# AdaLN layer with spiking WKV mixing, causal attention and top-two experts

A Trainium2 kernel in raw Bass, and a series of changes to it. Each change is traced through the code, then its result is given.

The kernel first runs a spiking WKV stage per batch: matmuls on the tensor engine, exponentials on scalar, and decay scans on vector whose quotient fills `row_all`, followed by a membrane recurrence over `T // U` turns. A software-pipelined loop, `iterations(run)`, then overlaps the front of batch `k + 2`, the attention of batch `k` in four quads of four heads, and the back of batch `k - 1`. Q and K are split into bf16 terms that pass through DRAM into `q_stack` and `k_stack`, and scores and outputs live in `S_ps`, `T_ps`, `O_ps` and `M_ps`. A last phase routes tokens and runs the expert matmuls. Every engine has its own instruction stream, and named semaphores with explicit counts order the engines against each other and, where the kernel asks for it, instructions of one engine.

## The inputs

The reference program's inputs, by name, type and shape:

~~~text
L0_attn_x: float32 [16, 512, 128]
L0_attn_W_r: float32 [128, 128]
L0_attn_b_r: float32 [128]
L0_attn_W_k: float32 [128, 128]
L0_attn_b_k: float32 [128]
L0_attn_W_v: float32 [128, 128]
L0_attn_b_v: float32 [128]
L0_attn_W_td: float32 [128, 128]
L0_attn_b_td: float32 [128]
L0_attn_global_decay: float32 [128]
L0_ffn_ln1_w: float32 [128]
L0_ffn_c_attn_w: float32 [128, 384]
L0_ffn_c_proj_w: float32 [128, 128]
L0_ffn_ln2_w: float32 [128]
L0_ffn_router_w: float32 [128, 8]
L0_ffn_w1: float32 [128, 2048]
L0_ffn_w2: float32 [2048, 128]
L0_c: float32 [16, 128]
L0_wmod: float32 [128, 768]
~~~

## The kernel

This version passes the check below. Parts that the changes do not touch are left out, as marked.

~~~python
import math
import concourse.bass as bass
from concourse import mybir
from contextlib import ExitStack
FP32 = mybir.dt.float32
BF16 = mybir.dt.bfloat16
ALU = mybir.AluOpType
ACT = mybir.ActivationFunctionType
AX = mybir.AxisListType
THRESH = 0.05
BETA = 0.3
WKV_EPS = 1e-6
LN_EPS = 1e-5
GATE_MIN = 0.25
MASKED = -3.0e38
def adaln_spiking_moe_layer(nc, x, W_r, b_r, W_k, b_k, W_v, b_v, W_td, b_td, global_decay, ln1_w, c_attn_w,
                            c_proj_w, ln2_w, router_w, w1, w2, c, wmod, out):
    B, T, D = x.shape
    P = 128
    NT = T // P
    HEADS, HD = 16, 8
    QUADS = 4
    HQ = HEADS // QUADS
    E = router_w.shape[1]
    F = w1.shape[1] // E
    FH = F // P
    SCORES = P * NT * (NT + 1) // 2
    NBLK = NT * (NT + 1) // 2
    TERMS = 6
    SPLIT = 3
    PROD = TERMS * HD
    SHIFT = 96
    U = 32
    Q_AT = {3: 0, 2: 512, 0: 896, 1: 1024}
    K_AT = {0: 0, 1: 512, 3: 896, 2: 1024}
    mod_rows = nc.dram_tensor("mod_rows", [B, 3, D], FP32).ap()
    mid = nc.dram_tensor("mid", [B, P, NT, D], FP32).ap()
    q_terms = [nc.dram_tensor(f"q_terms{i}", [D, TERMS, T], BF16).ap() for i in range(2)]
    k_terms = [nc.dram_tensor(f"k_terms{i}", [D, TERMS, T], BF16).ap() for i in range(2)]
# ... lines 40 to 42 left out
    with ctx:
        def sb(name, shape, dt=FP32):
            return ctx.enter_context(nc.sbuf_tensor(name, shape, dt))
        def pb(name, shape):
            return ctx.enter_context(nc.psum_tensor(name, shape, FP32))
        sems = {}
        def sem(name):
            if name not in sems:
                sems[name] = ctx.enter_context(nc.semaphore(name))
            return sems[name]
        def wait(eng, name, value):
            if not isinstance(value, int) or value > 0:
                eng.wait_ge(sem(name), value)
        def wait_apart(eng, name, value):
            wait(eng, name, value)
            if not isinstance(value, int):
                eng.wait_ge(sem("consts"), 1)
        def ds(b):
            return slice(b, b + 1) if isinstance(b, int) else bass.ds(b, 1)
        def dram(ap, b):
            return ap[ds(b)].rearrange("o p i d -> (o p) i d")
        row_all = sb("row_all", [P, B, T])
        logits_all = sb("logits_all", [P, B, NT, E])
        ident = sb("ident", [P, P])
# ... lines 67 to 76 left out
        ARENA = 26 * 1024
        arena = sb("arena", [P, ARENA])
        def carver():
            at = [0]
            def take(n, dt=FP32):
                words = n if dt == FP32 else n // 2
                v = arena[:, at[0]:at[0] + words]
                at[0] += words
                assert at[0] <= ARENA, at[0]
                return v if dt == FP32 else v.bitcast(dt)
            return take
# ... lines 88 to 96 left out
        def two(n):
            return [take(n) for _ in range(2)]
# ... lines 99 to 112 left out
        NL = B * NT
# ... lines 114 to 125 left out
        def buf(name):
            return sb(name, [P, NT, D])
# ... lines 128 to 141 left out
        ln_rstd = [sb(f"ln_rstd{i}", [P, NT]) for i in range(3)]
        blkmax = [sb(f"blkmax{i}", [P, HQ, NBLK]) for i in range(2)]
        rowmax = [sb(f"rowmax{i}", [P, HQ, NT]) for i in range(2)]
        shift = [sb(f"shift{i}", [HQ * NT, 2, P], BF16) for i in range(2)]
        o_sb = sb("o_sb", [P, T])
        o_rec = sb("o_rec", [P, NT, HQ])
        m_in = f_fp[:, 0, 0:B * U].rearrange("p (b u) -> p b u", b=B)
        m_out = f_fp[:, 1, 0:B * U].rearrange("p (b u) -> p b u", b=B)
        m_tmp = b_gate[:, 0:B]
        S_ps = pb("S_ps", [P, 3 * 512])
        T_ps = pb("T_ps", [P, 3 * 512])
        O_ps = pb("O_ps", [P, 512])
        M_ps = pb("M_ps", [P, 512])
        M_tiles = M_ps[:, :].rearrange("p (i d) -> p i d", i=NT)
        def bcast(ap, shape):
            return ap.broadcast_to(shape)
        JOBS = [("o", 0, -2), ("max", 0, 1), ("spk", 0, 2), ("route", 0, -2),
# ... lines 159 to 161 left out
        READER = {"o": "y_made", "max": "shift_made", "spk": "x1_made", "route": "logits_made", "y": "yT_made",
                  "proj": "x2_made", "z1": "z1T_made", "q": "q_out", "k": "k_out", "v": "v_out", "z2": "z2T_made"}
        PER_QUAD = ("o", "max")
        def job_index(job, k):
            kind, _, lag = job
            n = QUADS * k + lag if kind in PER_QUAD else k + lag
            last = QUADS * B if kind in PER_QUAD else B
            return n if not isinstance(k, int) or 0 <= n < last else None
        def wait_M_free(eng, kind, u, k):
            at = next(i for i, j in enumerate(JOBS) if j[0] == kind and j[1] == u)
            back = 0
            while True:
# ... lines 174 to 179 left out
                if n is not None:
                    wait(eng, READER[JOBS[at][0]], n + 1)
                    return
        def there(b):
            return not isinstance(b, int) or 0 <= b < B
        def iterations(run):
            def program(eng):
                for k in range(-2, 2):
                    run(k, k % 2)
                with eng.Fori(1, B // 2 - 1) as i:
                    run(i * 2, 0)
                    run(i * 2 + 1, 1)
                for k in range(B - 2, B + 2):
                    run(k, k % 2)
            return program
        block = ctx.enter_context(nc.Block())
        @block.sync
        def _(sp):
# ... lines 198 to 200 left out
            for i, v in enumerate((b_r, b_k, b_v, b_td, global_decay, ln1_w, ln2_w)):
                sp.dma_start(cols[:, i:i + 1], v.rearrange("(p o) -> p o", o=1)).then_inc(sem("weights_in"), 16)
            sp.wait_ge(sem("rows_made"), 1)
            sp.dma_start(mod_rows, row_t[0:B]).then_inc(sem("rows_saved"), 16)
            sp.wait_ge(sem("rows_saved"), 16)
            def load_x(b, p):
                wait(sp, "xhat_a", b - 1)
                sp.dma_start(a_x[p], dram(x_v, b)).then_inc(sem(f"x_in{p}"), 16)
            load_x(0, 0)
            load_x(1, 1)
            with sp.Fori(1, B // 2) as i:
                load_x(i * 2, 0)
                load_x(i * 2 + 1, 1)
            def shift_rows(k, p, q):
                n = QUADS * k + q
                b, u, pp = k + q // QUADS, q % QUADS, (p + q // QUADS) % 2
                if there(b):
                    sp.wait_ge(sem("shift_made"), n + 1)
                    for r in range(2):
                        dst = q_stack[pp][SHIFT + r:SHIFT + r + 1, HQ * u:HQ * (u + 1), :]
                        sp.dma_start(dst.rearrange("o h (i t) -> o (h i) t", i=NT),
                                     shift[u % 2][:, r, :]).then_inc(sem(f"shift_in{u % 2}"), 16)
            def run(k, p):
                if there(k + 2):
                    load_front(k + 2)
                shift_rows(k, p, 1)
                if there(k + 1):
                    b, pp = k + 1, 1 - p
                    sp.wait_ge(sem("parts_made"), b + 1)
                    wait(sp, "stacks_in", 32 * (b - 1))
                    q1, q2, q3 = (f_parts[:, 0, i:i + 1, :] for i in range(3))
                    sp.dma_start(q_terms[pp][:, 0:3], bcast(q1, [D, 3, T])).then_inc(sem("terms_out"), 16)
                    sp.dma_start(q_terms[pp][:, 3:5], bcast(q2, [D, 2, T])).then_inc(sem("terms_out"), 16)
                    sp.dma_start(q_terms[pp][:, 5:6], q3).then_inc(sem("terms_out"), 16)
                    sp.dma_start(k_terms[pp][:, 0:3], f_parts[:, 1, 0:3]).then_inc(sem("terms_out"), 16)
                    sp.dma_start(k_terms[pp][:, 3:5], f_parts[:, 1, 0:2]).then_inc(sem("terms_out"), 16)
                    sp.dma_start(k_terms[pp][:, 5:6], f_parts[:, 1, 0:1]).then_inc(sem("terms_out"), 16)
                    sp.wait_ge(sem("terms_out"), 96 * (b + 1))
                    wait(sp, "T_mm", HEADS * (b - 1))
                    if isinstance(b, int) and b < 2:
                        sp.wait_ge(sem("pads_set"), 1)
                    for stack, terms in ((q_stack[pp], q_terms[pp]), (k_stack[pp], k_terms[pp])):
                        sp.dma_start(stack[0:PROD], terms.rearrange("(h d) s t -> (d s) h t", d=HD)
                                     ).then_inc(sem("stacks_in"), 16)
                if there(k + 2):
                    sp.wait_ge(sem("x1_made"), k + 3)
                    sp.dma_start(dram(mid, k + 2), f_x1[:]).then_inc(sem("x1_saved"), 16)
                shift_rows(k, p, 2)
                if there(k - 1):
                    b = k - 1
                    wait(sp, "base_out", 16 * b)
                    sp.wait_ge(sem("x1_saved"), 16 * (b + 1))
                    sp.dma_start(b_x1[:], dram(mid, b)).then_inc(sem("x1_back"), 16)
                    sp.dma_start(b_gate[:], bcast(mod_rows[ds(b), 2, :], [P, D])).then_inc(sem("x1_back"), 16)
                shift_rows(k, p, 3)
                shift_rows(k, p, 4)
                if there(k - 1):
                    sp.wait_ge(sem("base_made"), k)
                    sp.dma_start(dram(out_v, k - 1), b_x1[:]).then_inc(sem("base_out"), 16)
            def load_front(b):
                wait(sp, "x1_made", b)
                sp.dma_start(f_x[:], dram(x_v, b)).then_inc(sem("x_in_f"), 16)
                wait(sp, "h_made", b)
                sp.dma_start(f_mod[:], bcast(mod_rows[ds(b), 0:2, :], [P, 2, D])).then_inc(sem("x_in_f"), 16)
            iterations(run)(sp)
            sp.wait_ge(sem("base_out"), 16 * B)
            for dst, src in ((w1_sb, w1), (w2_sb, w2.rearrange("(f p) d -> p f d", p=P))):
                sp.wait_ge(sem("z2_kept"), B)
                sp.wait_ge(sem("pv_mm"), QUADS * B)
                sp.dma_start(dst, src).then_inc(sem("w12_in"), 16)
            with sp.Fori(0, B) as b:
                sp.dma_start(base_c, dram(out_v, b)).then_inc(sem("base_in"), 16)
                sp.dma_start(gate_c, bcast(mod_rows[ds(b), 2, :], [P, D])).then_inc(sem("base_in"), 16)
                sp.wait_ge(sem("out_made"), b + 1)
                sp.dma_start(dram(out_v, b), base_c).then_inc(sem("out_saved"), 16)
                sp.wait_ge(sem("out_saved"), b * 16 + 16)
        @block.gpsimd
        def _(pool):
            g = nc.gpsimd
            g.memset(ident[:], 0.0).then_inc(sem("id0"), 1)
            g.memset(half[:], -0.5).then_inc(sem("half_set"), 1)
            g.memset(m_tmp, 0.0)
            g.memset(causal[:], 0.0).then_inc(sem("id0"), 1)
            pool.wait_ge(sem("id0"), 2)
            g.affine_select(out=ident[:], in_=ident[:], compare_op=ALU.not_equal, fill=1.0, base=0,
                            pattern=[[-1, P]], channel_multiplier=1).then_inc(sem("id1"), 1)
            g.affine_select(out=causal[:], in_=causal[:], compare_op=ALU.is_ge, fill=MASKED, base=0,
                            pattern=[[-1, P]], channel_multiplier=1).then_inc(sem("id1"), 1)
            pool.wait_ge(sem("id1"), 2)
            g.tensor_copy(ident_h[:], ident[:]).then_inc(sem("consts"), 1)
            for v in v_aug:
                g.memset(v[:, :, :, HD:HD + 1], 1.0).then_inc(sem("ones_set"), 1)
            pool.wait_ge(sem("half_set"), 1)
            def rstd_a(b, p):
                pool.wait_ge(sem("var_a"), b + 1)
                g.tensor_tensor(a_rstd[p], a_var[p], half[:], ALU.pow).then_inc(sem("rstd_a"), 1)
            with pool.Fori(0, B // 2) as i:
                rstd_a(i * 2, 0)
                rstd_a(i * 2 + 1, 1)
            pool.wait_ge(sem("inp_a"), B)
            for t in q_stack + k_stack:
                g.memset(t[0:SHIFT].bitcast(FP32), 0.0)
            for t in k_stack:
                last = g.memset(t[SHIFT:SHIFT + 2], 1.0)
            last.then_inc(sem("pads_set"), 1)
            pool.wait_ge(sem("pads_set"), 1)
            def rstd(i, b):
                pool.wait_ge(sem(f"var{i}"), b + 1)
                g.tensor_tensor(ln_rstd[i][:], ln_var[i][:], half[:], ALU.pow).then_inc(sem(f"rstd{i}"), 1)
            def keep(src, b):
                return g.tensor_copy(row_all[:, ds(b), :].rearrange("p o t -> p (o t)"), src)
            def mask(k, p, u):
                if there(k):
                    wait_apart(pool, "exp_made", HEADS * k + HQ * (u + 1))
                    for i in range(NT):
                        v = probs[u % 2][:, :, K_AT[i]:K_AT[i] + P]
                        last = g.affine_select(out=v, in_=v, compare_op=ALU.is_ge, fill=0.0, base=0,
                                               pattern=[[0, HQ], [1, P]], channel_multiplier=-1)
                    last.then_inc(sem("masked"), 1)
            def run(k, p):
                if there(k + 2):
                    b = k + 2
                    rstd(0, b)
                    pool.wait_ge(sem("z_made"), b + 1)
                    pool.wait_ge(sem("x_in_f"), 32 * (b + 1))
                    g.tensor_tensor(f_h[:], f_z[:], bcast(f_mod[:, 1:2, :], [P, NT, D]), ALU.mult
                                    ).then_inc(sem("h_half"), 1)
                    pool.wait_ge(sem("h_half"), b + 1)
                    g.tensor_tensor(f_h[:], f_h[:], bcast(f_mod[:, 0:1, :], [P, NT, D]), ALU.add
                                    ).then_inc(sem("h_made"), 1)
                    wait_apart(pool, "h_made", b + 1)
                    keep(f_h[:].rearrange("p i d -> p (i d)"), b).then_inc(sem("h_kept"), 1)
                mask(k, p, 0)
                if there(k + 1):
                    b, pp = k + 1, 1 - p
                    pool.wait_ge(sem("v_out"), b + 1)
                    wait_apart(pool, "pv_mm", QUADS * (b - 1))
                    g.tensor_copy(v_aug[pp][:, :, :, 0:HD], f_v[:].rearrange("p i (h d) -> p i h d", h=HEADS)
                                  ).then_inc(sem("v_put"), 1)
                if there(k + 2):
                    rstd(1, k + 2)
                mask(k, p, 1)
                if there(k - 1):
# ... lines 344 to 346 left out
                if there(k - 1):
                    pool.wait_ge(sem("z2_made"), b + 1)
                    pool.wait_ge(sem("x1_back"), 32 * (b + 1))
                    g.tensor_tensor(b_x2[:], b_x2[:], bcast(b_gate[:].rearrange("p (o d) -> p o d", o=1), [P, NT, D]),
                                    ALU.mult).then_inc(sem("gated"), 1)
                    pool.wait_ge(sem("gated"), b + 1)
                    g.tensor_tensor(b_x1[:], b_x1[:], b_x2[:], ALU.add).then_inc(sem("base_made"), 1)
                mask(k, p, 3)
                if there(k + 2):
                    b = k + 2
                    wait(pool, "terms_out", 96 * b)
                    wait_apart(pool, "k_out", b + 1)
                    g.tensor_copy(f_parts[:, :, 0, :], f_fp[:]).then_inc(sem("split"), 1)
                    pool.wait_ge(sem("split"), 4 * b + 1)
                    g.tensor_tensor(f_fp[:], f_fp[:], f_parts[:, :, 0, :], ALU.subtract).then_inc(sem("split"), 1)
                    wait_apart(pool, "split", 4 * b + 2)
                    g.tensor_copy(f_parts[:, :, 1, :], f_fp[:]).then_inc(sem("split"), 1)
                    pool.wait_ge(sem("split"), 4 * b + 3)
                    g.tensor_tensor(f_parts[:, :, 2, :], f_fp[:], f_parts[:, :, 1, :], ALU.subtract
                                    ).then_inc(sem("split"), 1)
                    pool.wait_ge(sem("split"), 4 * b + 4)
                    pool.sem_inc(sem("parts_made"), 1)
                if there(k - 1):
                    wait_apart(pool, "z2T_made", k)
                    keep(b_z2T[:], k - 1).then_inc(sem("z2_kept"), 1)
            iterations(run)(pool)
        @block.tensor
        def _(pe):
            t = nc.tensor
            pe.wait_ge(sem("consts"), 1)
            pe.wait_ge(sem("weights_in"), 16 * 15)
            for i in range(3):
# ... lines 379 to 386 left out
            def spiking(b, p):
                R_ps = (S_ps, T_ps)[p]
                pe.wait_ge(sem("xhat_a"), b + 1)
                if not (isinstance(b, int) and b == 0):
                    pe.wait_ge(sem("hT_a"), b)
# ... lines 392 to 405 left out
            def scores(k, p, q, j):
# ... lines 407 to 410 left out
                if h == 0:
                    pe.wait_ge(sem("stacks_in"), 32 * (b + 1))
                wait(pe, "blk_made", HEADS * b + h)
                for i in range(NT):
                    at = Q_AT[i]
# ... lines 416 to 419 left out
            def shifted(k, p, u, j):
                if not there(k):
                    return
                h = HQ * u + j
                if j == 0:
                    n = QUADS * k + u
                    pe.wait_ge(sem(f"shift_in{u % 2}"), (n - u % 2) * 16 + 32)
                wait(pe, "exp_made", HEADS * k + h)
                for i in range(NT):
                    last = t.matmul(T_ps[:, K_AT[i]:K_AT[i] + T - P * i], k_stack[p][0:SHIFT + 2, h, P * i:P * (i + 1)],
                                    q_stack[p][0:SHIFT + 2, h, P * i:T], start=True, stop=True)
                last.then_inc(sem("T_mm"), 1)
            def values(k, p, q):
                b, u, pp = k + q // QUADS, q % QUADS, (p + q // QUADS) % 2
                if not there(b):
                    return
                n = QUADS * k + q
                if u == 0:
                    pe.wait_ge(sem("v_put"), b + 1)
                pe.wait_ge(sem("masked"), n + 1)
                wait(pe, "o_out", n)
                for i in range(NT):
                    for j in range(HQ):
                        last = t.matmul(O_ps[32 * j:32 * j + HD + 1, P * i:T], v_aug[pp][:, i, HQ * u + j, :],
                                        probs[u % 2][:, j, K_AT[i]:K_AT[i] + T - P * i],
                                        start=(i == 0), stop=(i == NT - 1))
                last.then_inc(sem("pv_mm"), 1)
            def transposes(kind, k, u, ready, count, src, done, n=NT):
                if job_index(next(j for j in JOBS if j[0] == kind and j[1] == u), k) is None:
                    return
                pe.wait_ge(sem(ready), count)
                wait_M_free(pe, kind, u, k)
                for i in range(n):
                    last = t.transpose(M_ps[:, i * P:(i + 1) * P], src(i), ident[:])
                last.then_inc(sem(done), 1)
            def run(k, p):
                for u in range(QUADS):
                    for j in range(HQ):
# ... lines 458 to 470 left out
                        if (u, j) == (0, 3) and there(k - 2):
                            pe.wait_ge(sem("z2T_made"), k - 1)
                            wait_M_free(pe, "route", u, k)
                            for i in range(NT):
                                last = t.matmul(M_ps[:, i * E:(i + 1) * E], b_z2T[:, i * P:(i + 1) * P], wrout[:],
                                                start=True, stop=True)
                            last.then_inc(sem("route_mm"), 1)
                        if (u, j) == (1, 2):
                            transposes("y", k, u, "y_made", QUADS * k, lambda i: b_y[:, i, :], "y_tr")
# ... lines 480 to 498 left out
                                                    wqkv[:, 2 * D:3 * D], start=True, stop=True)
                                last.then_inc(sem("v_mm"), 1)
                            transposes("z2", k, u, "z2_made", k, lambda i: b_z2[:, i, :], "z2_tr")
                    values(k, p, u - 1)
            iterations(run)(pe)
            pe.wait_ge(sem("w12_in"), 32)
            pe.wait_ge(sem("w1_scaled"), 1)
            pe.wait_ge(sem("z2_kept"), B)
            pe.sem_inc(sem("down_mm"), 2)
            with pe.Fori(0, B) as b:
                for e in range(E):
                    H_ps, Y_ps, n = (S_ps, T_ps)[e % 2], (O_ps, M_ps)[e % 2], b * E + e
                    pe.wait_ge(sem("gelu_made"), n + 1)
# ... lines 512 to 523 left out
        def _(act):
# ... lines 525 to 530 left out
            def spiking(b, p):
                R_ps = (S_ps, T_ps)[p]
                act.wait_ge(sem("xT_a"), b + 1)
                wait(act, "rkv_a", b - 1)
                col = lambda i: mod_cm[:, i, ds(b)]
                a.activation(a_hT[p], M_ps[:, :], ACT.Identity, bias=col(0), scale=col(1)).then_inc(sem("hT_a"), 1)
                act.wait_ge(sem("rkv_a"), b + 1)
                wait(act, "inp_a", b - 1)
                a.activation(a_er[p], R_ps[:, 0:T], ACT.Exp, bias=BR, scale=-1.0)
                a.activation(a_ek[p], R_ps[:, T:2 * T], ACT.Exp, bias=BK).then_inc(sem("ek_a"), 1)
# ... lines 541 to 545 left out
            def run(k, p):
                for u in range(QUADS):
                    for j in range(HQ):
                        if there(k):
                            h = HQ * u + j
                            if j == 0:
                                wait(act, "pv_mm", QUADS * k + u - 1)
                            act.wait_ge(sem("T_mm"), HEADS * k + h + 1)
                            a.activation(probs[u % 2][:, j, :], T_ps[:, 0:SCORES], ACT.Exp).then_inc(sem("exp_made"), 1)
                        n = QUADS * k + u + 1
                        if j == 1 and job_index(("max", u, u + 1), k) is not None:
                            act.wait_ge(sem("max_tr"), n + 1)
                            v = (u + 1) % 2
                            wait(act, f"shift_in{v}", (n - v) * 16)
                            a.mul(shift[v][:, 0, :], M_ps[0:HQ * NT, 0:P], -1.0).then_inc(sem("shift_hi"), 1)
                        if (u, j) == (1, 2) and there(k - 1):
                            act.wait_ge(sem("y_tr"), k)
# ... lines 563 to 573 left out
                        if (u, j) == (3, 3):
# ... lines 575 to 578 left out
                            if there(k - 1):
                                act.wait_ge(sem("z2_tr"), k)
                                wait(act, "route_mm", k - 1)
                                wait(act, "z2_kept", k - 1)
                                a.copy(b_z2T[:], M_ps[:, :]).then_inc(sem("z2T_made"), 1)
                    n = QUADS * k + u - 1
                    if job_index(("o", 0, u - 1), k) is not None:
                        act.wait_ge(sem("pv_mm"), n + 1)
                        wait(act, "o_tr", n)
                        a.copy(o_sb[:], O_ps[:, :]).then_inc(sem("o_out"), 1)
# ... lines 589 to 600 left out
        def _(dve):
            v = nc.vector
            n_setup = [0]
            def link(ins):
                n_setup[0] += 1
                ins.then_inc(sem("setup_dve"), 1)
                dve.wait_ge(sem("setup_dve"), n_setup[0])
# ... lines 608 to 612 left out
            link(v.reciprocal(silu_t[:, 0, :], silu_t[:, 1, :]))
            v.tensor_tensor(silu_c, M_ps[:, 0:B], silu_t[:, 0, :], ALU.mult).then_inc(sem("silu_made"), 1)
            dve.wait_ge(sem("mod_mm"), 1)
            def gate(dst, src, t1, t2):
                link(v.tensor_scalar(t1, src, 0.0, 2.0, ALU.is_ge, ALU.mult))
                link(v.scalar_tensor_tensor(t2, t1, -1.0, src, ALU.add, ALU.mult))
                link(v.tensor_scalar(t2, t2, GATE_MIN, None, ALU.max))
                link(v.scalar_tensor_tensor(dst, t1, -1.0, t2, ALU.add, ALU.mult))
# ... lines 621 to 631 left out
            link(v.tensor_scalar(wrout[:], wrout[:], LN2, None, ALU.mult))
            v.memset(O_ps[:, :], 0.0).then_inc(sem("setup_done"), 1)
            def stats(x_t, st, mv, var, name, n, count):
                for i in range(NT):
                    last = v.bn_stats(st[:, i, :], x_t[:, i, :])
                last.then_inc(sem(name + "_c"), 1)
                wait_apart(dve, name + "_c", 2 * n + 1)
                for i in range(NT):
                    last = v.bn_aggr(mv[:, i, :], st[:, i, :])
                last.then_inc(sem(name + "_c"), 1)
                dve.wait_ge(sem(name + "_c"), 2 * n + 2)
                v.tensor_scalar_add(var, mv[:, :, 1], LN_EPS).then_inc(sem(name), 1)
            def normalise(dst, x_t, mv, rstd):
                for i in range(NT):
                    last = v.tensor_scalar(dst[:, i, :], x_t[:, i, :], mv[:, i, 0:1], rstd[:, i:i + 1],
                                           ALU.subtract, ALU.mult)
                return last
            def stats_a(b, p):
                half_b = b // 2 if isinstance(b, int) else None
                dve.wait_ge(sem(f"x_in{p}"), (b - p) * 8 + 16)
                wait(dve, "rstd_a", b - 1)
                stats(a_x[p], a_stats[p], a_mv[p], a_var[p], "var_a", b, None)
            def xhat_a(b, p):
                dve.wait_ge(sem("rstd_a"), b + 1)
                wait(dve, "xT_a", b - 1)
                normalise(a_xhat[p], a_x[p], a_mv[p], a_rstd[p]).then_inc(sem("xhat_a"), 1)
            def spiking(b, p, more=True):
                R_ps = (S_ps, T_ps)[p]
# ... lines 660 to 664 left out
                v.tensor_tensor_scan(a_sb, bcast(TD, [P, T]), a_ek[p], 0.0, ALU.mult, ALU.add
                                     ).then_inc(sem("wkv_a"), 1)
                v.tensor_scalar_add(a_er1, a_er[p], 1.0)
                dve.wait_ge(sem("kv_a"), b + 1)
                v.tensor_tensor_scan(a_sa, bcast(TD, [P, T]), a_kv, 0.0, ALU.mult, ALU.add).then_inc(sem("wkv_a"), 1)
                if more:
                    xhat_a(b + 1, 1 - p)
                dve.wait_ge(sem("wkv_a"), 5 * b + 1)
                v.scalar_tensor_tensor(a_den0, a_ek[p], GD, a_sb, ALU.mult, ALU.add).then_inc(sem("wkv_a"), 1)
                dve.wait_ge(sem("wkv_a"), 5 * b + 2)
                v.scalar_tensor_tensor(a_num, a_kv, GD, a_sa, ALU.mult, ALU.add)
                dve.wait_ge(sem("wkv_a"), 5 * b + 3)
                v.scalar_tensor_tensor(a_den, a_den0, WKV_EPS, a_er1, ALU.add, ALU.mult).then_inc(sem("wkv_a"), 1)
                dve.wait_ge(sem("wkv_a"), 5 * b + 4)
                v.reciprocal(a_rec, a_den).then_inc(sem("wkv_a"), 1)
                dve.wait_ge(sem("wkv_a"), 5 * b + 5)
                v.scalar_tensor_tensor(row_all[:, ds(b), :].rearrange("p o t -> p (o t)"), a_num, 1.0 / THRESH, a_rec,
                                       ALU.mult, ALU.mult).then_inc(sem("inp_a"), 1)
            stats_a(0, 0)
            xhat_a(0, 0)
            spiking(0, 0)
            spiking(1, 1)
# ... lines 687 to 689 left out
            spiking(B - 2, 0)
            spiking(B - 1, 1, more=False)
            dve.wait_ge(sem("inp_a"), B)
            v.memset(m_out[:, :, U - 1], 0.0).then_inc(sem("mem"), 1)
            with dve.Fori(0, T // U) as turn:
                done = turn * (2 * U + 2)
                wait_apart(dve, "mem", done + 1)
                v.tensor_copy(m_in, row_all[:, :, bass.ds(turn * U, U)]).then_inc(sem("mem"), 1)
                dve.wait_ge(sem("mem"), done + 2)
                for j in range(U):
                    prev = m_out[:, :, (j - 1) % U]
                    v.scalar_tensor_tensor(m_tmp, prev, 1.0, m_in[:, :, j], ALU.is_gt, ALU.subtract
                                           ).then_inc(sem("mem"), 1)
                    dve.wait_ge(sem("mem"), done + 2 * j + 3)
                    v.scalar_tensor_tensor(m_out[:, :, j], prev, BETA, m_tmp, ALU.mult, ALU.subtract
                                           ).then_inc(sem("mem"), 1)
                    (wait_apart if j == U - 1 else wait)(dve, "mem", done + 2 * j + 4)
                v.tensor_copy(row_all[:, :, bass.ds(turn * U, U)], m_out).then_inc(sem("mem"), 1)
            dve.wait_ge(sem("mem"), 1 + (T // U) * (2 * U + 2))
            def row(b):
                return row_all[:, ds(b), :].rearrange("p o t -> p (o t)")
            def run(k, p):
                if there(k + 2):
# ... lines 713 to 715 left out
                for u in range(QUADS):
                    s_b, s_u = k + (u + 2) // QUADS, (u + 2) % QUADS
                    for j in range(HQ):
                        if there(s_b):
                            dve.wait_ge(sem("S_mm"), HEADS * s_b + HQ * s_u + j + 1)
                            v.tensor_reduce(blkmax[u % 2][:, j, :],
                                            S_ps[:, 0:SCORES].rearrange("p (n t) -> p n t", n=NBLK), AX.X, ALU.max
                                            ).then_inc(sem("blk_made"), 1)
                        if j == 1:
                            if job_index(("o", u, u - 2), k) is not None:
# ... lines 726 to 733 left out
                                v.tensor_tensor(b_y[:, :, h0 * HD:(h0 + HQ) * HD].rearrange("p i (h d) -> p i h d", h=HQ),
                                                heads[:, :, :, 0:HD],
                                                bcast(o_rec[:].rearrange("p i (h o) -> p i h o", o=1), [P, NT, HQ, HD]),
                                                ALU.mult).then_inc(sem("y_made"), 1)
                            if job_index(("max", u, u + 1), k) is not None:
                                n = QUADS * k + u + 1
                                w = (u + 1) % 2
                                dve.wait_ge(sem("shift_hi"), n + 1)
                                v.scalar_tensor_tensor(shift[w][:, 1, :], M_ps[0:HQ * NT, 0:P], -1.0, shift[w][:, 0, :],
                                                       ALU.mult, ALU.subtract).then_inc(sem("shift_made"), 1)
                        if (u, j) == (0, 2) and there(k + 2):
                            b = k + 2
                            dve.wait_ge(sem("spk_tr"), b + 1)
                            dve.wait_ge(sem("x_in_f"), 32 * (b + 1))
                            wait(dve, "x1_saved", 16 * b)
                            v.tensor_tensor(f_x1[:], f_x[:], M_tiles, ALU.add).then_inc(sem("x1_made"), 1)
                            dve.wait_ge(sem("x1_made"), b + 1)
                            stats(f_x1, ln_stats[0], ln_mv[0], ln_var[0][:], "var0", b, None)
                        if (u, j) == (0, 3):
                            if there(k - 2):
                                wait_apart(dve, "route_mm", k - 1)
                                v.tensor_copy(logits_all[:, ds(k - 2), :, :].rearrange("p o i e -> p (o i e)"),
                                              M_ps[:, 0:NT * E]).then_inc(sem("logits_made"), 1)
                            if there(k + 2):
                                dve.wait_ge(sem("rstd0"), k + 3)
                                wait(dve, "z1_tr", k + 2)
                                normalise(f_z, f_x1, ln_mv[0], ln_rstd[0]).then_inc(sem("z_made"), 1)
                        if (u, j) == (1, 2) and there(k + 2):
                            dve.wait_ge(sem("h_made"), k + 3)
                            stats(f_h, ln_stats[1], ln_mv[1], ln_var[1][:], "var1", k + 2, None)
                        if (u, j) == (1, 3) and there(k + 2):
                            dve.wait_ge(sem("rstd1"), k + 3)
                            normalise(f_z, f_h, ln_mv[1], ln_rstd[1]).then_inc(sem("z1_made"), 1)
                        if (u, j) == (2, 0) and there(k - 1):
                            b = k - 1
                            dve.wait_ge(sem("proj_mm"), b + 1)
                            dve.wait_ge(sem("h_kept"), b + 1)
                            wait(dve, "base_made", b)
                            v.tensor_tensor(b_x2[:].rearrange("p i d -> p (i d)"), row(b), M_ps[:, :], ALU.add
                                            ).then_inc(sem("x2_made"), 1)
# ... lines 774 to 779 left out
                    if there(s_b):
                        n = QUADS * s_b + s_u
                        dve.wait_ge(sem("blk_made"), HQ * n + HQ)
                        wait(dve, "max_tr", n - 1)
                        bm, rm = blkmax[u % 2], rowmax[u % 2]
# ... lines 785 to 790 left out
            def chain(ins):
                n_route[0] += 1
                ins.then_inc(sem("routing"), 1)
                dve.wait_ge(sem("routing"), n_route[0])
# ... lines 795 to 797 left out
            def wide(col):
                return bcast(col.rearrange("p (n o) -> p n o", o=1), [P, NL, E])
# ... lines 800 to 803 left out
            def first_max(src, mx, first, onehot):
                chain(v.tensor_reduce(mx, src, AX.X, ALU.max))
                chain(v.tensor_tensor(r_eq, src, wide(mx), ALU.is_equal))
                chain(v.tensor_tensor(r_k, r_eq, places, ALU.mult))
                chain(v.tensor_reduce(first, r_k, AX.X, ALU.max))
                chain(v.tensor_tensor(onehot, places, wide(first), ALU.is_equal))
# ... lines 810 to 814 left out
            chain(v.tensor_scalar_add(r_s, r_e2, 1.0))
            chain(v.reciprocal(r_r1, r_s))
            chain(v.tensor_tensor(r_r2, r_r1, r_e2, ALU.mult))
            chain(v.tensor_tensor(r_eq, r_o1, wide(r_r1), ALU.mult))
            chain(v.tensor_tensor(r_k, r_o2, wide(r_r2), ALU.mult))
            chain(v.tensor_tensor(rw, r_eq, r_k, ALU.add))
            dve.wait_ge(sem("w12_in"), 32)
            v.tensor_scalar(w1_sb, w1_sb, LN2, None, ALU.mult).then_inc(sem("w1_scaled"), 1)
            dve.sem_inc(sem("acc_made"), 2)
            with dve.Fori(0, B) as b:
                v.tensor_copy(rw_b, rw[:, bass.ds(b * NT, NT), :]).then_inc(sem("rw_b"), 1)
                dve.wait_ge(sem("rw_b"), b + 1)
                for e in range(E):
                    Y_ps, n = (O_ps, M_ps)[e % 2], b * E + e
# ... lines 829 to 842 left out
                dve.wait_ge(sem("gated_c"), b + 1)
                v.tensor_tensor(base_c, base_c, acc, ALU.add).then_inc(sem("out_made"), 1)
_INS = ['x', 'W_r', 'b_r', 'W_k', 'b_k', 'W_v', 'b_v', 'W_td', 'b_td', 'global_decay']
_FFN = ['ln1_w', 'c_attn_w', 'c_proj_w', 'ln2_w', 'router_w', 'w1', 'w2']
_NAMES = ['L0_attn_' + n for n in _INS] + ['L0_ffn_' + n for n in _FFN] + ['L0_c', 'L0_wmod']
def kernel(**inputs):
# ... lines 849 to 854 left out
    for name in _NAMES:
        a = _np.ascontiguousarray(inputs[name])
        arrays[f"in_{name}_dram"] = a
        args.append(nc.dram_tensor(f"in_{name}_dram", a.shape, _mybir.dt.from_np(a.dtype), kind="ExternalInput").ap())
    shape = inputs['L0_attn_x'].shape
    out = nc.dram_tensor("out_0_dram", shape, _mybir.dt.float32, kind="ExternalOutput").ap()
# ... lines 861 to 864 left out
~~~

## The check

Each version is built for the chip and then run in the instruction-level simulator with its race detector on. The run must end, and the outputs must be finite and agree with the reference within bounds. A version can fail by a data race (a PSUM bank conflict among them), a semaphore race, a deadlock, NaN or inf, wrong values, a read of memory that it has not written, or a refusal by the build. The simulator fills memory that was never written with NaN and refuses most reads of bytes that still belong to an earlier tile.

## Change 1, to the kernel above

~~~diff
--- before.py
+++ after.py
@@ -53,10 +53,6 @@
         def wait(eng, name, value):
             if not isinstance(value, int) or value > 0:
                 eng.wait_ge(sem(name), value)
-        def wait_apart(eng, name, value):
-            wait(eng, name, value)
-            if not isinstance(value, int):
-                eng.wait_ge(sem("consts"), 1)
         def ds(b):
             return slice(b, b + 1) if isinstance(b, int) else bass.ds(b, 1)
         def dram(ap, b):
@@ -303,7 +299,6 @@
             for t in k_stack:
                 last = g.memset(t[SHIFT:SHIFT + 2], 1.0)
             last.then_inc(sem("pads_set"), 1)
-            pool.wait_ge(sem("pads_set"), 1)
             def rstd(i, b):
                 pool.wait_ge(sem(f"var{i}"), b + 1)
                 g.tensor_tensor(ln_rstd[i][:], ln_var[i][:], half[:], ALU.pow).then_inc(sem(f"rstd{i}"), 1)
@@ -311,7 +306,7 @@
                 return g.tensor_copy(row_all[:, ds(b), :].rearrange("p o t -> p (o t)"), src)
             def mask(k, p, u):
                 if there(k):
-                    wait_apart(pool, "exp_made", HEADS * k + HQ * (u + 1))
+                    pool.wait_ge(sem("exp_made"), HEADS * k + HQ * (u + 1))
                     for i in range(NT):
                         v = probs[u % 2][:, :, K_AT[i]:K_AT[i] + P]
                         last = g.affine_select(out=v, in_=v, compare_op=ALU.is_ge, fill=0.0, base=0,
@@ -328,13 +323,13 @@
                     pool.wait_ge(sem("h_half"), b + 1)
                     g.tensor_tensor(f_h[:], f_h[:], bcast(f_mod[:, 0:1, :], [P, NT, D]), ALU.add
                                     ).then_inc(sem("h_made"), 1)
-                    wait_apart(pool, "h_made", b + 1)
+                    pool.wait_ge(sem("h_made"), b + 1)
                     keep(f_h[:].rearrange("p i d -> p (i d)"), b).then_inc(sem("h_kept"), 1)
                 mask(k, p, 0)
                 if there(k + 1):
                     b, pp = k + 1, 1 - p
                     pool.wait_ge(sem("v_out"), b + 1)
-                    wait_apart(pool, "pv_mm", QUADS * (b - 1))
+                    wait(pool, "pv_mm", QUADS * (b - 1))
                     g.tensor_copy(v_aug[pp][:, :, :, 0:HD], f_v[:].rearrange("p i (h d) -> p i h d", h=HEADS)
                                   ).then_inc(sem("v_put"), 1)
                 if there(k + 2):
@@ -355,11 +350,11 @@
                 if there(k + 2):
                     b = k + 2
                     wait(pool, "terms_out", 96 * b)
-                    wait_apart(pool, "k_out", b + 1)
+                    pool.wait_ge(sem("k_out"), b + 1)
                     g.tensor_copy(f_parts[:, :, 0, :], f_fp[:]).then_inc(sem("split"), 1)
                     pool.wait_ge(sem("split"), 4 * b + 1)
                     g.tensor_tensor(f_fp[:], f_fp[:], f_parts[:, :, 0, :], ALU.subtract).then_inc(sem("split"), 1)
-                    wait_apart(pool, "split", 4 * b + 2)
+                    pool.wait_ge(sem("split"), 4 * b + 2)
                     g.tensor_copy(f_parts[:, :, 1, :], f_fp[:]).then_inc(sem("split"), 1)
                     pool.wait_ge(sem("split"), 4 * b + 3)
                     g.tensor_tensor(f_parts[:, :, 2, :], f_fp[:], f_parts[:, :, 1, :], ALU.subtract
@@ -367,7 +362,7 @@
                     pool.wait_ge(sem("split"), 4 * b + 4)
                     pool.sem_inc(sem("parts_made"), 1)
                 if there(k - 1):
-                    wait_apart(pool, "z2T_made", k)
+                    pool.wait_ge(sem("z2T_made"), k)
                     keep(b_z2T[:], k - 1).then_inc(sem("z2_kept"), 1)
             iterations(run)(pool)
         @block.tensor
@@ -502,7 +497,6 @@
                     values(k, p, u - 1)
             iterations(run)(pe)
             pe.wait_ge(sem("w12_in"), 32)
-            pe.wait_ge(sem("w1_scaled"), 1)
             pe.wait_ge(sem("z2_kept"), B)
             pe.sem_inc(sem("down_mm"), 2)
             with pe.Fori(0, B) as b:
@@ -635,7 +629,7 @@
                 for i in range(NT):
                     last = v.bn_stats(st[:, i, :], x_t[:, i, :])
                 last.then_inc(sem(name + "_c"), 1)
-                wait_apart(dve, name + "_c", 2 * n + 1)
+                dve.wait_ge(sem(name + "_c"), 2 * n + 1)
                 for i in range(NT):
                     last = v.bn_aggr(mv[:, i, :], st[:, i, :])
                 last.then_inc(sem(name + "_c"), 1)
@@ -693,7 +687,7 @@
             v.memset(m_out[:, :, U - 1], 0.0).then_inc(sem("mem"), 1)
             with dve.Fori(0, T // U) as turn:
                 done = turn * (2 * U + 2)
-                wait_apart(dve, "mem", done + 1)
+                dve.wait_ge(sem("mem"), done + 1)
                 v.tensor_copy(m_in, row_all[:, :, bass.ds(turn * U, U)]).then_inc(sem("mem"), 1)
                 dve.wait_ge(sem("mem"), done + 2)
                 for j in range(U):
@@ -703,7 +697,7 @@
                     dve.wait_ge(sem("mem"), done + 2 * j + 3)
                     v.scalar_tensor_tensor(m_out[:, :, j], prev, BETA, m_tmp, ALU.mult, ALU.subtract
                                            ).then_inc(sem("mem"), 1)
-                    (wait_apart if j == U - 1 else wait)(dve, "mem", done + 2 * j + 4)
+                    dve.wait_ge(sem("mem"), done + 2 * j + 4)
                 v.tensor_copy(row_all[:, :, bass.ds(turn * U, U)], m_out).then_inc(sem("mem"), 1)
             dve.wait_ge(sem("mem"), 1 + (T // U) * (2 * U + 2))
             def row(b):
@@ -751,7 +745,7 @@
                             stats(f_x1, ln_stats[0], ln_mv[0], ln_var[0][:], "var0", b, None)
                         if (u, j) == (0, 3):
                             if there(k - 2):
-                                wait_apart(dve, "route_mm", k - 1)
+                                dve.wait_ge(sem("route_mm"), k - 1)
                                 v.tensor_copy(logits_all[:, ds(k - 2), :, :].rearrange("p o i e -> p (o i e)"),
                                               M_ps[:, 0:NT * E]).then_inc(sem("logits_made"), 1)
                             if there(k + 2):
@@ -818,8 +812,6 @@
             chain(v.tensor_tensor(r_eq, r_o1, wide(r_r1), ALU.mult))
             chain(v.tensor_tensor(r_k, r_o2, wide(r_r2), ALU.mult))
             chain(v.tensor_tensor(rw, r_eq, r_k, ALU.add))
-            dve.wait_ge(sem("w12_in"), 32)
-            v.tensor_scalar(w1_sb, w1_sb, LN2, None, ALU.mult).then_inc(sem("w1_scaled"), 1)
             dve.sem_inc(sem("acc_made"), 2)
             with dve.Fori(0, B) as b:
                 v.tensor_copy(rw_b, rw[:, bass.ds(b * NT, NT), :]).then_inc(sem("rw_b"), 1)
~~~

The change removes the `wait_apart` helper and its extra `consts` waits, gpsimd's own wait on `pads_set`, and vector's multiplication of `w1_sb` by `LN2` with the `w1_scaled` handshake. Two things are to be checked: whether the loop waits on register values still order the instructions they precede without the `consts` wait, and whether the expert matmuls read a `w1_sb` that carries every factor the reference applies.

`wait_apart` issued the requested wait and, for a loop value, one for `consts` at 1. Each site keeps its semaphore and threshold. `dve.wait_ge(sem("wkv_a"), 5 * b + 5)` already stood directly before a write to `row_all[:, ds(b), :]`, so the register waits still order their instructions.

Sync loads `w1_sb` from `w1`, and the removed `tensor_scalar` multiplied it by `LN2`. `wrout` still is multiplied, so `b_z2T` carries no such factor and the expert matmuls lose it. That fault lies in the last loop.

Pool breaks first. Its last setup memset writes `t[SHIFT:SHIFT + 2]`, partitions 96 and 97; then `run(-2, 0)` opens with `rstd(0, b)`, a `pow` over 128 partitions. Between them stands only `var0` at 1, raised by vector; sync waits for `pads_set` after `parts_made`, which Pool raises later. The Trainium skill's GPSIMD page says consecutive Pool instructions are no barrier between Q7 cores. The memset starts at partition 96 and the `pow` at partition 0; the check counts cores from an instruction's first partition, so different cores write partitions 96 and 97 in the two, and it refuses such writes to one group of 16 partitions unordered, even at different bytes.

Verdict: it fails with a data race.

Result: the version failed with a data race.

~~~text
RaceCondition: Serialization hazard (Pool instruction with Q7 core 0 writing SBUF partitions 96-111 then Pool instruction with Q7 core 6 writing SBUF partitions 96-111): the earlier instruction is Pool instruction #44 and engine Pool is only synchronized with Pool instructions through #38 when the current instruction issues; two Q7 cores both reading, or both writing, the same 16 SBUF partitions at the same time can corrupt data and hang the Pool engine (seen on trn2 hardware). Make the Pool engine wait for the earlier instruction's completion before it issues the current one.
Earlier instruction:
I-473 :  PL Memset out=[dt.bfloat16@arena_set+5136384:[[53248, 2], [1, 8192]]] mode=Const constant=16256  update:S[pads_set]++1
Current instruction:
[cut]
~~~

## Change 2, to the kernel above

This one passes the check and is taken as given; a later change starts from it.

~~~diff
--- before.py
+++ after.py
@@ -53,10 +53,6 @@
         def wait(eng, name, value):
             if not isinstance(value, int) or value > 0:
                 eng.wait_ge(sem(name), value)
-        def wait_apart(eng, name, value):
-            wait(eng, name, value)
-            if not isinstance(value, int):
-                eng.wait_ge(sem("consts"), 1)
         def ds(b):
             return slice(b, b + 1) if isinstance(b, int) else bass.ds(b, 1)
         def dram(ap, b):
@@ -145,8 +141,8 @@
         shift = [sb(f"shift{i}", [HQ * NT, 2, P], BF16) for i in range(2)]
         o_sb = sb("o_sb", [P, T])
         o_rec = sb("o_rec", [P, NT, HQ])
-        m_in = f_fp[:, 0, 0:B * U].rearrange("p (b u) -> p b u", b=B)
-        m_out = f_fp[:, 1, 0:B * U].rearrange("p (b u) -> p b u", b=B)
+        m_in = f_fp[:, 0, :].rearrange("p (b u) -> p b u", b=B)
+        m_out = f_fp[:, 1, :].rearrange("p (b u) -> p b u", b=B)
         m_tmp = b_gate[:, 0:B]
         S_ps = pb("S_ps", [P, 3 * 512])
         T_ps = pb("T_ps", [P, 3 * 512])
@@ -311,7 +307,7 @@
                 return g.tensor_copy(row_all[:, ds(b), :].rearrange("p o t -> p (o t)"), src)
             def mask(k, p, u):
                 if there(k):
-                    wait_apart(pool, "exp_made", HEADS * k + HQ * (u + 1))
+                    pool.wait_ge(sem("exp_made"), HEADS * k + HQ * (u + 1))
                     for i in range(NT):
                         v = probs[u % 2][:, :, K_AT[i]:K_AT[i] + P]
                         last = g.affine_select(out=v, in_=v, compare_op=ALU.is_ge, fill=0.0, base=0,
@@ -328,13 +324,13 @@
                     pool.wait_ge(sem("h_half"), b + 1)
                     g.tensor_tensor(f_h[:], f_h[:], bcast(f_mod[:, 0:1, :], [P, NT, D]), ALU.add
                                     ).then_inc(sem("h_made"), 1)
-                    wait_apart(pool, "h_made", b + 1)
+                    pool.wait_ge(sem("h_made"), b + 1)
                     keep(f_h[:].rearrange("p i d -> p (i d)"), b).then_inc(sem("h_kept"), 1)
                 mask(k, p, 0)
                 if there(k + 1):
                     b, pp = k + 1, 1 - p
                     pool.wait_ge(sem("v_out"), b + 1)
-                    wait_apart(pool, "pv_mm", QUADS * (b - 1))
+                    wait(pool, "pv_mm", QUADS * (b - 1))
                     g.tensor_copy(v_aug[pp][:, :, :, 0:HD], f_v[:].rearrange("p i (h d) -> p i h d", h=HEADS)
                                   ).then_inc(sem("v_put"), 1)
                 if there(k + 2):
@@ -355,11 +351,11 @@
                 if there(k + 2):
                     b = k + 2
                     wait(pool, "terms_out", 96 * b)
-                    wait_apart(pool, "k_out", b + 1)
+                    pool.wait_ge(sem("k_out"), b + 1)
                     g.tensor_copy(f_parts[:, :, 0, :], f_fp[:]).then_inc(sem("split"), 1)
                     pool.wait_ge(sem("split"), 4 * b + 1)
                     g.tensor_tensor(f_fp[:], f_fp[:], f_parts[:, :, 0, :], ALU.subtract).then_inc(sem("split"), 1)
-                    wait_apart(pool, "split", 4 * b + 2)
+                    pool.wait_ge(sem("split"), 4 * b + 2)
                     g.tensor_copy(f_parts[:, :, 1, :], f_fp[:]).then_inc(sem("split"), 1)
                     pool.wait_ge(sem("split"), 4 * b + 3)
                     g.tensor_tensor(f_parts[:, :, 2, :], f_fp[:], f_parts[:, :, 1, :], ALU.subtract
@@ -367,7 +363,7 @@
                     pool.wait_ge(sem("split"), 4 * b + 4)
                     pool.sem_inc(sem("parts_made"), 1)
                 if there(k - 1):
-                    wait_apart(pool, "z2T_made", k)
+                    pool.wait_ge(sem("z2T_made"), k)
                     keep(b_z2T[:], k - 1).then_inc(sem("z2_kept"), 1)
             iterations(run)(pool)
         @block.tensor
@@ -635,7 +631,7 @@
                 for i in range(NT):
                     last = v.bn_stats(st[:, i, :], x_t[:, i, :])
                 last.then_inc(sem(name + "_c"), 1)
-                wait_apart(dve, name + "_c", 2 * n + 1)
+                dve.wait_ge(sem(name + "_c"), 2 * n + 1)
                 for i in range(NT):
                     last = v.bn_aggr(mv[:, i, :], st[:, i, :])
                 last.then_inc(sem(name + "_c"), 1)
@@ -693,7 +689,7 @@
             v.memset(m_out[:, :, U - 1], 0.0).then_inc(sem("mem"), 1)
             with dve.Fori(0, T // U) as turn:
                 done = turn * (2 * U + 2)
-                wait_apart(dve, "mem", done + 1)
+                dve.wait_ge(sem("mem"), done + 1)
                 v.tensor_copy(m_in, row_all[:, :, bass.ds(turn * U, U)]).then_inc(sem("mem"), 1)
                 dve.wait_ge(sem("mem"), done + 2)
                 for j in range(U):
@@ -703,7 +699,7 @@
                     dve.wait_ge(sem("mem"), done + 2 * j + 3)
                     v.scalar_tensor_tensor(m_out[:, :, j], prev, BETA, m_tmp, ALU.mult, ALU.subtract
                                            ).then_inc(sem("mem"), 1)
-                    (wait_apart if j == U - 1 else wait)(dve, "mem", done + 2 * j + 4)
+                    dve.wait_ge(sem("mem"), done + 2 * j + 4)
                 v.tensor_copy(row_all[:, :, bass.ds(turn * U, U)], m_out).then_inc(sem("mem"), 1)
             dve.wait_ge(sem("mem"), 1 + (T // U) * (2 * U + 2))
             def row(b):
@@ -751,7 +747,7 @@
                             stats(f_x1, ln_stats[0], ln_mv[0], ln_var[0][:], "var0", b, None)
                         if (u, j) == (0, 3):
                             if there(k - 2):
-                                wait_apart(dve, "route_mm", k - 1)
+                                dve.wait_ge(sem("route_mm"), k - 1)
                                 v.tensor_copy(logits_all[:, ds(k - 2), :, :].rearrange("p o i e -> p (o i e)"),
                                               M_ps[:, 0:NT * E]).then_inc(sem("logits_made"), 1)
                             if there(k + 2):
~~~

## Change 3, on top of change 2

~~~diff
--- before.py
+++ after.py
@@ -141,8 +141,8 @@
         shift = [sb(f"shift{i}", [HQ * NT, 2, P], BF16) for i in range(2)]
         o_sb = sb("o_sb", [P, T])
         o_rec = sb("o_rec", [P, NT, HQ])
-        m_in = f_fp[:, 0, :].rearrange("p (b u) -> p b u", b=B)
-        m_out = f_fp[:, 1, :].rearrange("p (b u) -> p b u", b=B)
+        m_in = f_fp[:, 0, 0:B * U].rearrange("p (b u) -> p b u", b=B)
+        m_out = f_fp[:, 1, 0:B * U].rearrange("p (b u) -> p b u", b=B)
         m_tmp = b_gate[:, 0:B]
         S_ps = pb("S_ps", [P, 3 * 512])
         T_ps = pb("T_ps", [P, 3 * 512])
@@ -665,15 +665,14 @@
                 v.tensor_tensor_scan(a_sa, bcast(TD, [P, T]), a_kv, 0.0, ALU.mult, ALU.add).then_inc(sem("wkv_a"), 1)
                 if more:
                     xhat_a(b + 1, 1 - p)
-                dve.wait_ge(sem("wkv_a"), 5 * b + 1)
                 v.scalar_tensor_tensor(a_den0, a_ek[p], GD, a_sb, ALU.mult, ALU.add).then_inc(sem("wkv_a"), 1)
-                dve.wait_ge(sem("wkv_a"), 5 * b + 2)
+                dve.wait_ge(sem("wkv_a"), 4 * b + 1)
                 v.scalar_tensor_tensor(a_num, a_kv, GD, a_sa, ALU.mult, ALU.add)
-                dve.wait_ge(sem("wkv_a"), 5 * b + 3)
+                dve.wait_ge(sem("wkv_a"), 4 * b + 2)
                 v.scalar_tensor_tensor(a_den, a_den0, WKV_EPS, a_er1, ALU.add, ALU.mult).then_inc(sem("wkv_a"), 1)
-                dve.wait_ge(sem("wkv_a"), 5 * b + 4)
+                dve.wait_ge(sem("wkv_a"), 4 * b + 3)
                 v.reciprocal(a_rec, a_den).then_inc(sem("wkv_a"), 1)
-                dve.wait_ge(sem("wkv_a"), 5 * b + 5)
+                dve.wait_ge(sem("wkv_a"), 4 * b + 4)
                 v.scalar_tensor_tensor(row_all[:, ds(b), :].rearrange("p o t -> p (o t)"), a_num, 1.0 / THRESH, a_rec,
                                        ALU.mult, ALU.mult).then_inc(sem("inp_a"), 1)
             stats_a(0, 0)
~~~

The change slices `m_in` and `m_out` to `B * U` columns again, drops the `wkv_a` wait before `a_den0`, and renumbers the remaining `wkv_a` waits from a stride of five to four. Two things are to be checked: whether the scan's write of `a_sb` is complete before `a_den0` reads it, and whether each new threshold matches the `wkv_a` increments that `spiking` makes per batch.

The scan that writes `a_sb` raises `wkv_a`, and `a_den0` reads `a_sb`. Between them `spiking(0, 0)` issues `a_er1`, the `a_sa` scan and the normalisation of batch 1, with waits on `kv_a` and `rstd_a`. The scan raises neither, and Pool's `rstd_a` waits for `var_a`. The dropped `5 * b + 1` was the wait that counted the scan, so in batch 0 the read of `a_sb` is unordered against its write. The Trainium skill's VectorE page says program order does not make such a read safe; it also measured that one intervening op removes the stale read, so it is the check's rule that this read breaks.

Increments stay five per batch: two scans, `a_den0`, `a_den`, `a_rec`. In batch 0 the thresholds 1, 2, 3, 4 guard reads that need 2, 3, 4, 5, and the gap grows by one per batch. `v.reciprocal(a_rec, a_den)` directly follows the write of `a_den`, so that measurement does not excuse this second fault. It is met later, because `a_den0` issues before all four waits.

Verdict: it fails with a data race.

Result: the version failed with a data race.

~~~text
RaceCondition: Single-core race (core 0)
READ(arena) without proper synchronization with prior op WRITE(arena) which is DVE instruction #46, but this READ is only synchronized with DVE instructions through #45.
Prior Instruction I-4336 : DVE TensorScalarPtr out=[dt.float32@arena_set+8736:[[26624, 128], [1, 512]]] in=[dt.float32@cols_set+3:[[8, 128], [0, 512]], 0, dt.float32@arena_set+5152:[[26624, 128], [1, 512]]] op0=AluOpType.mult reverse0=False op1=AluOpType.add reverse1=False apply_transpose=False is_tensor_scalar_addr=False is_scalar_tensor_tensor=True is_tensor_tensor_scan=True negate_second_output=False  update:S[wkv_a]++1
[cut]
~~~

## Change 4, to the kernel above

~~~diff
--- before.py
+++ after.py
@@ -54,9 +54,9 @@
             if not isinstance(value, int) or value > 0:
                 eng.wait_ge(sem(name), value)
         def wait_apart(eng, name, value):
-            wait(eng, name, value)
             if not isinstance(value, int):
                 eng.wait_ge(sem("consts"), 1)
+            wait(eng, name, value)
         def ds(b):
             return slice(b, b + 1) if isinstance(b, int) else bass.ds(b, 1)
         def dram(ap, b):
@@ -204,7 +204,7 @@
             sp.dma_start(mod_rows, row_t[0:B]).then_inc(sem("rows_saved"), 16)
             sp.wait_ge(sem("rows_saved"), 16)
             def load_x(b, p):
-                wait(sp, "xhat_a", b - 1)
+                wait_apart(sp, "xhat_a", b - 1)
                 sp.dma_start(a_x[p], dram(x_v, b)).then_inc(sem(f"x_in{p}"), 16)
             load_x(0, 0)
             load_x(1, 1)
@@ -215,7 +215,7 @@
                 n = QUADS * k + q
                 b, u, pp = k + q // QUADS, q % QUADS, (p + q // QUADS) % 2
                 if there(b):
-                    sp.wait_ge(sem("shift_made"), n + 1)
+                    wait_apart(sp, "shift_made", n + 1)
                     for r in range(2):
                         dst = q_stack[pp][SHIFT + r:SHIFT + r + 1, HQ * u:HQ * (u + 1), :]
                         sp.dma_start(dst.rearrange("o h (i t) -> o (h i) t", i=NT),
@@ -226,8 +226,8 @@
                 shift_rows(k, p, 1)
                 if there(k + 1):
                     b, pp = k + 1, 1 - p
-                    sp.wait_ge(sem("parts_made"), b + 1)
-                    wait(sp, "stacks_in", 32 * (b - 1))
+                    wait_apart(sp, "parts_made", b + 1)
+                    wait_apart(sp, "stacks_in", 32 * (b - 1))
                     q1, q2, q3 = (f_parts[:, 0, i:i + 1, :] for i in range(3))
                     sp.dma_start(q_terms[pp][:, 0:3], bcast(q1, [D, 3, T])).then_inc(sem("terms_out"), 16)
                     sp.dma_start(q_terms[pp][:, 3:5], bcast(q2, [D, 2, T])).then_inc(sem("terms_out"), 16)
@@ -235,32 +235,32 @@
                     sp.dma_start(k_terms[pp][:, 0:3], f_parts[:, 1, 0:3]).then_inc(sem("terms_out"), 16)
                     sp.dma_start(k_terms[pp][:, 3:5], f_parts[:, 1, 0:2]).then_inc(sem("terms_out"), 16)
                     sp.dma_start(k_terms[pp][:, 5:6], f_parts[:, 1, 0:1]).then_inc(sem("terms_out"), 16)
-                    sp.wait_ge(sem("terms_out"), 96 * (b + 1))
-                    wait(sp, "T_mm", HEADS * (b - 1))
+                    wait_apart(sp, "terms_out", 96 * (b + 1))
+                    wait_apart(sp, "T_mm", HEADS * (b - 1))
                     if isinstance(b, int) and b < 2:
                         sp.wait_ge(sem("pads_set"), 1)
                     for stack, terms in ((q_stack[pp], q_terms[pp]), (k_stack[pp], k_terms[pp])):
                         sp.dma_start(stack[0:PROD], terms.rearrange("(h d) s t -> (d s) h t", d=HD)
                                      ).then_inc(sem("stacks_in"), 16)
                 if there(k + 2):
-                    sp.wait_ge(sem("x1_made"), k + 3)
+                    wait_apart(sp, "x1_made", k + 3)
                     sp.dma_start(dram(mid, k + 2), f_x1[:]).then_inc(sem("x1_saved"), 16)
                 shift_rows(k, p, 2)
                 if there(k - 1):
                     b = k - 1
-                    wait(sp, "base_out", 16 * b)
-                    sp.wait_ge(sem("x1_saved"), 16 * (b + 1))
+                    wait_apart(sp, "base_out", 16 * b)
+                    wait_apart(sp, "x1_saved", 16 * (b + 1))
                     sp.dma_start(b_x1[:], dram(mid, b)).then_inc(sem("x1_back"), 16)
                     sp.dma_start(b_gate[:], bcast(mod_rows[ds(b), 2, :], [P, D])).then_inc(sem("x1_back"), 16)
                 shift_rows(k, p, 3)
                 shift_rows(k, p, 4)
                 if there(k - 1):
-                    sp.wait_ge(sem("base_made"), k)
+                    wait_apart(sp, "base_made", k)
                     sp.dma_start(dram(out_v, k - 1), b_x1[:]).then_inc(sem("base_out"), 16)
             def load_front(b):
-                wait(sp, "x1_made", b)
+                wait_apart(sp, "x1_made", b)
                 sp.dma_start(f_x[:], dram(x_v, b)).then_inc(sem("x_in_f"), 16)
-                wait(sp, "h_made", b)
+                wait_apart(sp, "h_made", b)
                 sp.dma_start(f_mod[:], bcast(mod_rows[ds(b), 0:2, :], [P, 2, D])).then_inc(sem("x_in_f"), 16)
             iterations(run)(sp)
             sp.wait_ge(sem("base_out"), 16 * B)
@@ -271,9 +271,9 @@
             with sp.Fori(0, B) as b:
                 sp.dma_start(base_c, dram(out_v, b)).then_inc(sem("base_in"), 16)
                 sp.dma_start(gate_c, bcast(mod_rows[ds(b), 2, :], [P, D])).then_inc(sem("base_in"), 16)
-                sp.wait_ge(sem("out_made"), b + 1)
+                wait_apart(sp, "out_made", b + 1)
                 sp.dma_start(dram(out_v, b), base_c).then_inc(sem("out_saved"), 16)
-                sp.wait_ge(sem("out_saved"), b * 16 + 16)
+                wait_apart(sp, "out_saved", b * 16 + 16)
         @block.gpsimd
         def _(pool):
             g = nc.gpsimd
~~~

The change makes `wait_apart` issue its `consts` wait before the requested wait instead of after it, and uses the helper for most loop-dependent waits on the sync engine. Two things are to be checked: whether `consts` reaches 1 without depending on any sync-engine work queued behind the new waits, and whether a register-valued wait may stand directly before the instruction it guards, including those with loop-dependent addresses.

Pool raises `consts` on `g.tensor_copy(ident_h[:], ident[:])`. Before that it waits for `id0` at 2, raised by its memsets of `ident` and `causal`, and for `id1` at 2, raised by its two `affine_select`s. No sync semaphore stands in that path, so `consts` reaches 1 whatever sync waits for, and no circle closes.

The swapped order keeps both conditions ahead of the guarded instruction; the Trainium skill's DMA page places a DMA's semaphore wait on the issuing sequencer, before dispatch. The starting code already has `wait(sp, "x1_made", b)` directly before `sp.dma_start(f_x[:], dram(x_v, b))`, and `dve.wait_ge(sem("wkv_a"), 5 * b + 5)` directly before a write to `row_all[:, ds(b), :]`. Loop-dependent addresses therefore follow a register wait on both kinds of instruction.

For Python integers the helper reduces to `wait`, which skips values below 1. Under `there`, the smallest values of the former `sp.wait_ge` calls are 1 for `shift_made`, `parts_made`, `x1_made` and `base_made`, 16 for `x1_saved` and 96 for `terms_out`. Every DMA keeps its count.

Verdict: it passes the check.

Result: the version passed the check.
